# A change to a kernel

A Trainium2 kernel in raw Bass. Each change is traced through the code before it is run; then its result is given, and at the end why.

## The inputs

From the reference program:

~~~python
kernel_name = 'mk_xattn_ffn_d1_seqx_r4_d9d9d3'
~~~

The reference program's inputs, by name, type and shape:

~~~text
x: float32 [16, 256, 512]
ctx_2048: float32 [16, 256, 512]
L0_ffn_gate_up_packed: int32 [2816, 64]
L0_ffn_gate_up_scales: float16 [4, 2816]
L0_ffn_down_packed: int32 [512, 176]
L0_ffn_down_scales: float16 [11, 512]
~~~

## The kernel

This version passes the check below. Parts that the changes do not touch are left out, as marked.

~~~python
import concourse.bass as bass
from concourse import mybir
from contextlib import ExitStack
F32 = mybir.dt.float32
F32R = mybir.dt.float32r
F16 = mybir.dt.float16
F8 = mybir.dt.float8e4
U32 = mybir.dt.uint32
ALU = mybir.AluOpType
ACT = mybir.ActivationFunctionType
AXIS_X = mybir.AxisListType.X
P = 128
ROWS_PER_BATCH = 256
J = ROWS_PER_BATCH // P
RT = 2 * J
LN_EPS = 1e-5
RMS_EPS = 1e-6
WEIGHT_UNIT = 64.0
XN2_UNIT = 1024.0
def xattn_ffn_kernel(nc, x, ctx_in, gu_packed, gu_scales, dn_packed, dn_scales, out):
    B, S, D = x.shape
    I = dn_scales.shape[0] * P
    G = D // P
    T = I // P
    WG = P // 8
    MACROS = B // 2
    MACRO_ROWS = RT * P
    x_rows = x.rearrange("b s d -> (b s) d")
    ctx_rows = ctx_in.rearrange("b s d -> (b s) d")
    out_rows = out.rearrange("b s d -> (b s) d")
    GROUP_SUMS = T * 2 * G
    HALF_SUMS = GROUP_SUMS // 2
    GU_CHUNKS = [(0, 4), (4, 8), (8, 11)]
    DN_CHUNKS = [(0, 4), (4, 8), (8, 11)]
    CHUNK_WORDS = 2 * 4 * D // 8
    es = ExitStack()
    with es:
        def sb(name, shape, dt):
            return es.enter_context(nc.sbuf_tensor(name, shape, dt))
        def sem(name):
            return es.enter_context(nc.semaphore(name))
        gateupT = sb("gateupT", [P, G, 2, I], F16)
        with ExitStack() as scratch:
            def tmp(name, shape, dt):
                return scratch.enter_context(nc.sbuf_tensor(name, shape, dt))
            gu_words = tmp("gu_words", [P, 2 * T, D // 8], U32)
            gu_raised = tmp("gu_raised", [P, 2, CHUNK_WORDS], U32)
            gu_magnitudes = tmp("gu_magnitudes", [P, 2, 2, CHUNK_WORDS], U32)
            gu_codes = tmp("gu_codes", [P, 2 * T * (D // 8), 2], U32)
        down_hi = sb("down_hi", [P, T, D], F32R)
        down_lo = sb("down_lo", [P, T, D], F32R)
        gu_scale = sb("gu_scale", [P, G, 2, T], F32)
        dn_scale = sb("dn_scale", [P, G, T], F32)
        ident32 = sb("ident32", [P, P], F32)
        ident16 = sb("ident16", [P, P], F16)
        nibble_ident = sb("nibble_ident", [P, P], F16)
        minus_half = sb("minus_half", [P, RT], F32)
        x_sb = [sb(f"x_sb{b}", [P, J, D], F32) for b in range(2)]
        ctx_sb = [sb(f"ctx_sb{b}", [P, J, D], F32) for b in range(2)]
        xn_hi = sb("xn_hi", [P, J, D], F32R)
        xn_lo = sb("xn_lo", [P, J, D], F32R)
        ctx_hi = sb("ctx_hi", [P, J, D], F32R)
        ctx_lo = sb("ctx_lo", [P, J, D], F32R)
        work = sb("work", [P, 2, D], F32)
        exp_hi = sb("exp_hi", [P, G, D], F32R)
        exp_lo = sb("exp_lo", [P, G, D], F32R)
        ctxT_hi = sb("ctxT_hi", [P, G, ROWS_PER_BATCH], F32R)
# ... lines 68 to 81 left out
        sq_sum = sb("sq_sum", [P, RT], F32)
        mean_sq = sb("mean_sq", [P, RT], F32)
        inv_rms = sb("inv_rms", [P, RT], F32)
        with ExitStack() as scratch:
            def tmp(name, shape, dt):
                return scratch.enter_context(nc.sbuf_tensor(name, shape, dt))
            dn_words = tmp("dn_words", [P, G, I // 8], U32)
            dn_raised = tmp("dn_raised", [P, 2, CHUNK_WORDS], U32)
            dn_magnitudes = tmp("dn_magnitudes", [P, 2, 2, CHUNK_WORDS], U32)
            dn_codes = tmp("dn_codes", [P, G * (I // 8), 2], U32)
            diag = tmp("diag", [P, 2, G, 4, P], F16)
            gu_scale_rows = tmp("gu_scale_rows", [G * 2 * T, P], F16)
            gu_scale_mixed = tmp("gu_scale_mixed", [G * 2 * T, P], F16)
            dn_scale_rows = tmp("dn_scale_rows", [T, D], F16)
        part_a = sb("part_a", [P, 2, MACRO_ROWS], F32)
        part_b = sb("part_b", [P, 2, MACRO_ROWS], F32)
        gate_up = sb("gate_up", [P, 2, MACRO_ROWS], F32)
        tanh_g = sb("tanh_g", [P, MACRO_ROWS], F32)
        h = sb("h", [P, MACRO_ROWS], F32)
        HBUF = 2
        h_hi = sb("h_hi", [P, HBUF, MACRO_ROWS], F32R)
        h_lo = sb("h_lo", [P, HBUF, MACRO_ROWS], F32R)
        x2_cur = sb("x2_cur", [P, RT, D], F32)
        square = sb("square", [P, D], F16)
        def is_first(m):
            return isinstance(m, int) and m == 0
        psD = [es.enter_context(nc.psum_tensor(f"psD{i}", [P, D], F32)) for i in range(RT)]
        psG = [es.enter_context(nc.psum_tensor(f"psG{i}", [P, D], F32)) for i in range(3)]
        psA = es.enter_context(nc.psum_tensor("psA", [P, D], F32))
        SUM_USES = GROUP_SUMS + G - 1
        def bank(a, b, i):
            if is_first(a):
                return ([psA, psG[2]] if b == 0 else [psG[0], psG[1]])[i]
            return psA
        def sum_bank(m, t, n):
            return psG[(m * SUM_USES + t * 2 * G + n) % 3]
        def turn_bank(a, k):
            return psG[(a * SUM_USES - (G - 1) + k) % 3] if k < G - 1 else psA
        x_in = [sem(f"x_in{b}") for b in range(2)]
        ctx_loaded = [sem(f"ctx_loaded{b}") for b in range(2)]
        gu_words_in = sem("gu_words_in")
        dn_words_in = sem("dn_words_in")
        scales_in = sem("scales_in")
        x2_copied = sem("x2_copied")
        out_stored = sem("out_stored")
        ident_made = sem("ident_made")
        orders_mixed = sem("orders_mixed")
        scales_turned = sem("scales_turned")
        scales_ready = sem("scales_ready")
        bits_masked = sem("bits_masked")
        decoded = sem("decoded")
        weights_turned = sem("weights_turned")
        gu_copied = sem("gu_copied")
        down_hi_done = sem("down_hi_done")
        down_lo_done = sem("down_lo_done")
        diag_made = sem("diag_made")
        ln1_stats = sem("ln1_stats")
        ln1_aggr = sem("ln1_aggr")
        ln1_var = sem("ln1_var")
# ... lines 141 to 180 left out
        def later(count):
            return not isinstance(count, int) or count > 0
        def mixed(t):
            return t.rearrange("p (w b h) -> p w h b", b=4, h=2)
        def unmixed(t):
            return t.rearrange("p (w h b) -> p w h b", h=2, b=4)
        def words_of(c):
            if c < len(GU_CHUNKS):
                t0, t1 = GU_CHUNKS[c]
                return gu_words[:, :, :].rearrange("p (k t) w -> p k (t w)", k=2)[:, :, t0 * 64:t1 * 64]
            g0, g1 = DN_CHUNKS[c - len(GU_CHUNKS)]
            return dn_words[:, :, g0 * WG:g1 * WG]
        def codes_of(c, half):
            if c < len(GU_CHUNKS):
                t0, t1 = GU_CHUNKS[c]
                codes = gu_codes[:, :, :].rearrange("p (k n) h -> p k n h", k=2)
                return codes[:, :, t0 * 64:t1 * 64, half]
            g0, g1 = DN_CHUNKS[c - len(GU_CHUNKS)]
            codes = dn_codes[:, :, :].rearrange("p (o n) h -> p o n h", o=G)
            return codes[:, :, g0 * WG:g1 * WG, half]
        def raised_of(c):
            return (gu_raised if c < len(GU_CHUNKS) else dn_raised)[:, c % 2, :]
        def magnitudes_of(c, half):
            return (gu_magnitudes if c < len(GU_CHUNKS) else dn_magnitudes)[:, c % 2, half, :]
        def gu_group(k, t, g):
            at = (k * T + t) * (D // 8) + g * WG
            return gu_codes[:, at:at + WG, :].rearrange("p w h -> p (w h)").bitcast(F8)
        def dn_group(o, g):
            at = o * (I // 8) + g * WG
            return dn_codes[:, at:at + WG, :].rearrange("p w h -> p (w h)").bitcast(F8)
        def down_users(m, t):
            before = t - HBUF if t >= HBUF else max(u for u in range(T) if u % HBUF == t % HBUF) - T
            return m * (T * RT) + (before + 1) * RT
        @block.sync
        def _(sp):
            def load_x(a, b):
                sp.dma_start(x_sb[b][:, :, :],
                             x_rows[bass.ds(a * MACRO_ROWS + b * ROWS_PER_BATCH, ROWS_PER_BATCH), :]
                             .rearrange("(j p) d -> p j d", p=P)).then_inc(x_in[b], 16)
            def load_ctx(a, b):
                sp.dma_start(ctx_sb[b][:, :, :],
                             ctx_rows[bass.ds(a * MACRO_ROWS + b * ROWS_PER_BATCH, ROWS_PER_BATCH), :]
                             .rearrange("(j p) d -> p j d", p=P)).then_inc(ctx_loaded[b], 16)
            def store(m):
                sp.wait_ge(final_done, m * RT + RT)
                sp.dma_start(out_rows[bass.ds(m * MACRO_ROWS, MACRO_ROWS), :].rearrange("(r p) d -> p r d", p=P),
                             x2_cur[:, :, :]).then_inc(out_stored, 16)
            def copy_x2(m):
                if later(m * 16):
                    sp.wait_ge(out_stored, m * 16)
                sp.wait_ge(x2_done, m * RT + RT)
                sp.dma_start(x2_cur[:, :, :], x2_new[:, :, :]).then_inc(x2_copied, 16)
            def next_loads(a):
                for b in range(2):
                    sp.wait_ge(x2_done, a * RT + J * (b + 1))
                    load_x(a + 1, b)
                sp.wait_ge(xn2_turned, a * G + G)
                for b in range(2):
                    load_ctx(a + 1, b)
# ... lines 240 to 264 left out
        def _(pe):
            def three_passes(bank, stationary, moving, first, last):
                (s_hi, s_lo), (m_hi, m_lo) = stationary, moving
                nc.tensor.matmul(bank, s_hi, m_hi, start=first, stop=False)
                nc.tensor.matmul(bank, s_lo, m_hi, start=False, stop=False)
                return nc.tensor.matmul(bank, s_hi, m_lo, start=False, stop=last)
            def scores(a, b, e):
                q = a * 2 + b
                pe.wait_ge(xn_lo_done, q * J + J)
                pe.wait_ge(ctx_lo_done, q * J + J)
                if is_first(a):
                    if e >= 2:
                        pe.wait_ge(exp_done, q * G + e - 1)
                elif e > 0:
                    pe.wait_ge(exp_done, q * G + e)
                elif b == 0:
                    pe.wait_ge(xT_lo_done, a * G)
                else:
                    pe.wait_ge(x2_done, q * J)
                for j in range(J):
                    last = three_passes(bank(a, b, e % 2)[:, :],
                                        (ctx_hi[:, j, e * P:(e + 1) * P], ctx_lo[:, j, e * P:(e + 1) * P]),
                                        (xn_hi[:, j, :], xn_lo[:, j, :]), j == 0, j == J - 1)
                last.then_inc(scores_done, 1)
            def turn_ctx(a, b, pair):
                q = a * 2 + b
                if is_first(a):
                    pe.wait_ge(exp_done, q * G + 3 + pair)
                elif pair == 0:
                    pe.wait_ge(exp_done, q * G + G)
                else:
                    pe.wait_ge(ctxT_lo_done, q * G + 2)
                if is_first(a) and b == 0 and pair == 0:
                    pe.wait_ge(ident_made, 4)
                for k in range(2):
                    for j in range(J):
                        e = 2 * pair + k
                        last = nc.tensor.transpose(bank(a, b, pair)[:, (k * J + j) * P:(k * J + j + 1) * P],
                                                   ctx_sb[b][:, j, e * P:(e + 1) * P], ident32[:, :])
                last.then_inc(ctx_turned, 1)
            def mix(a, b, j, e):
                q = a * 2 + b
                if e == 0:
                    pe.wait_ge(ctxT_lo_done, q * G + G)
                    pe.wait_ge(exp_lo_done, q * G + G)
                    if j > 0 and not is_first(a):
                        pe.wait_ge(x2_done, q * J + j)
                last = three_passes(bank(a, b, j)[:, :],
                                    (ctxT_hi[:, e, j * P:(j + 1) * P], ctxT_lo[:, e, j * P:(j + 1) * P]),
                                    (exp_hi[:, e, :], exp_lo[:, e, :]), e == 0, e == G - 1)
                if e == G - 1:
                    last.then_inc(mix_done, 1)
            def turn_xn2(a):
                pe.wait_ge(xn2_done, a * RT + RT)
                for k in range(G):
# ... lines 320 to 324 left out
                    for rt in range(RT):
                        last = nc.tensor.transpose(turn_bank(a, k)[:, rt * P:(rt + 1) * P],
                                                   ctx_sb[rt // J][:, rt % J, k * P:(k + 1) * P], ident32[:, :])
                    last.then_inc(xn2_turned, 1)
            def group_sum(m, t, n):
                k, g = n // G, n % G
# ... lines 331 to 341 left out
                nc.tensor.matmul(sum_bank(m, t, n)[:, :], w, xT_hi[:, g, :], start=True, stop=False)
                nc.tensor.matmul(sum_bank(m, t, n)[:, :], w, xT_lo[:, g, :], start=False, stop=True).then_inc(group_sums, 1)
            def down(m, t, rt):
                if rt == 0:
                    pe.wait_ge(h_lo_done, m * T + t + 1)
                if t == 0:
                    if later(m * RT - RT + rt + 1):
                        pe.wait_ge(final_done, m * RT - RT + rt + 1)
                if is_first(m) and t == 0 and rt == 0:
                    pe.wait_ge(down_lo_done, T)
                cols = slice(rt * P, (rt + 1) * P)
                three_passes(psD[rt][:, :], (h_hi[:, t % HBUF, cols], h_lo[:, t % HBUF, cols]),
                             (down_hi[:, t, :], down_lo[:, t, :]), t == 0, t == T - 1).then_inc(down_done, 1)
            def turn_scales():
                pe.wait_ge(scales_in, 32)
                pe.wait_ge(orders_mixed, 2)
                nc.tensor.matmul(psD[0][:, 0:G * 2 * T], gu_scale_mixed[:, :], ident16[0:G * 2 * T, 0:G * 2 * T],
                                 start=True, stop=True).then_inc(scales_turned, 1)
                for o in range(G):
                    last = nc.tensor.matmul(psD[1][:, o * T:(o + 1) * T], dn_scale_rows[:, o * P:(o + 1) * P],
                                            ident16[0:T, 0:T], start=True, stop=True)
                last.then_inc(scales_turned, 1)
            def turn_weights(c):
                pe.wait_ge(decoded, 2 * c + 2)
                if c == 0:
                    pe.wait_ge(scales_ready, 2)
                if c < len(GU_CHUNKS):
                    t0, t1 = GU_CHUNKS[c]
                    for i in range(2 * (t1 - t0)):
                        use = 2 * t0 + i
                        k, t = i // (t1 - t0), t0 + i % (t1 - t0)
                        if later(use - RT + 1):
                            pe.wait_ge(gu_copied, use - RT + 1)
                        for g in range(G):
                            last = nc.tensor.matmul(psD[use % RT][:, g * P:(g + 1) * P], gu_group(k, t, g),
                                                    nibble_ident[:, :], start=True, stop=True)
                        last.then_inc(weights_turned, 1)
                else:
                    g0, g1 = DN_CHUNKS[c - len(GU_CHUNKS)]
                    pe.wait_ge(diag_made, c - len(GU_CHUNKS) + 1)
                    for g in range(g0, g1):
                        use = 2 * T + g
                        if use - RT < 2 * T:
                            pe.wait_ge(gu_copied, use - RT + 1)
                        else:
                            pe.wait_ge(down_lo_done, g - RT + 1)
                        for o in range(G):
                            last = nc.tensor.matmul(psD[use % RT][:, o * P:(o + 1) * P], dn_group(o, g),
                                                    diag[:, (c - len(GU_CHUNKS)) % 2, o, g - g0, :],
                                                    start=True, stop=True)
                        last.then_inc(weights_turned, 1)
            def ffn(m, attend):
                first = is_first(m)
# ... lines 395 to 578 left out
                group_sum(m, 10, 7)
                down(m, 8, 1)
                down(m, 8, 2)
                if attend:
                    turn_xn2(m + 1)
                down(m, 8, 3)
            turn_scales()
            scores(0, 0, 0)
            scores(0, 0, 1)
            scores(0, 0, 2)
            turn_weights(0)
            scores(0, 0, 3)
            turn_ctx(0, 0, 0)
            turn_ctx(0, 0, 1)
            turn_weights(1)
            mix(0, 0, 0, 0)
            mix(0, 0, 0, 1)
            mix(0, 0, 0, 2)
            mix(0, 0, 0, 3)
            mix(0, 0, 1, 0)
            mix(0, 0, 1, 1)
# ... lines 600 to 628 left out
        def _(dve):
            def layer_norm_stats(src, mean_var, stats, names, q):
                stats_sem, aggr_sem = names
                for j in range(J):
                    nc.vector.bn_stats(stats[:, j, :], src(j)).then_inc(stats_sem, 1)
                dve.wait_ge(stats_sem, q * J + J)
                for j in range(J):
                    nc.vector.bn_aggr(mean_var[:, j, :], stats[:, j, :]).then_inc(aggr_sem, 1)
            def ln1(a, b):
                dve.wait_ge(x_in[b], a * 16 + 16)
                layer_norm_stats(lambda j: x_sb[b][:, j, :], mv1[:, J * b:J * b + J, :],
                                 bn[:, 0, J * b:J * b + J, :], (ln1_stats, ln1_aggr), a * 2 + b)
            def normalise1(a, b, j):
                q = a * 2 + b
                dve.wait_ge(rstd1_done, q + 1)
                if later(q * G):
                    dve.wait_ge(exp_lo_done, q * G)
                nc.vector.tensor_scalar(work[:, j, :], x_sb[b][:, j, :], mv1[:, J * b + j, 0:1],
                                        rstd1[:, J * b + j:J * b + j + 1],
                                        ALU.subtract, ALU.mult).then_inc(xn_done, 1)
            def maximum(a, b, e):
                q = a * 2 + b
                dve.wait_ge(scores_done, q * G + e + 1)
                nc.vector.tensor_reduce(neg_max[:, e:e + 1], bank(a, b, e % 2)[:, :], AXIS_X, ALU.max,
                                        negate=True).then_inc(max_done, 1)
            def inverse_sums(a, b):
                q = a * 2 + b
                dve.wait_ge(exp_done, q * G + G)
                nc.vector.reciprocal(inv_sum[:, :], exp_sum[:, :]).then_inc(inv_sum_done, 1)
            def split_ctxT(a, b, pair):
                q = a * 2 + b
                dve.wait_ge(ctx_turned, q * 2 + pair + 1)
                if pair == 0:
                    dve.wait_ge(inv_sum_done, q + 1)
                    if later(q * J):
                        dve.wait_ge(mix_done, q * J)
                dve.wait_ge(ctxT_hi_done, q * G + 2 * pair + 2)
                for k in range(2):
                    e = 2 * pair + k
                    nc.vector.scalar_tensor_tensor(out=ctxT_lo[:, e, :], in0=bank(a, b, pair)[:, k * 256:(k + 1) * 256],
                                                   scalar=inv_sum[:, e:e + 1], in1=ctxT_hi[:, e, :].bitcast(F32),
                                                   op0=ALU.mult, op1=ALU.subtract).then_inc(ctxT_lo_done, 1)
            def residual(a, b, j):
                q = a * 2 + b
                dve.wait_ge(mix_done, q * J + j + 1)
                if later(a * 16):
                    dve.wait_ge(x2_copied, a * 16)
                nc.vector.tensor_tensor(x2_new[:, J * b + j, :], bank(a, b, j)[:, :], x_sb[b][:, j, :],
                                        ALU.add).then_inc(x2_done, 1)
            def ln2(a, b):
                q = a * 2 + b
                dve.wait_ge(x2_done, q * J + J)
                layer_norm_stats(lambda j: x2_new[:, J * b + j, :], mv2[:, J * b:J * b + J, :],
                                 bn[:, 1, J * b:J * b + J, :], (ln2_stats, ln2_aggr), q)
            def normalise2(a, b, j):
                q = a * 2 + b
                dve.wait_ge(rstd2_done, q + 1)
                rt = J * b + j
                nc.vector.tensor_scalar(unmixed(ctx_sb[b][:, j, :]), mixed(x2_new[:, rt, :]), mv2[:, rt, 0:1],
                                        rstd2[:, rt:rt + 1], ALU.subtract, ALU.mult).then_inc(xn2_done, 1)
            def split_xT(a):
                for k in range(G):
                    dve.wait_ge(xT_hi_done, a * G + k + 1)
                    nc.vector.tensor_tensor(xT_lo[:, k, :], turn_bank(a, k)[:, :], xT_hi[:, k, :],
                                            ALU.subtract).then_inc(xT_lo_done, 1)
            def scale_odd(m, t, n):
                k, g = n // G, n % G
                half = m * HALF_SUMS + (t * 8 + n) // 2
                dve.wait_ge(group_sums, m * GROUP_SUMS + t * 8 + n + 1)
                dve.wait_ge(even_scaled, half + 1)
                part = (part_a if g == 1 else part_b)[:, k, :]
                nc.vector.scalar_tensor_tensor(out=part, in0=sum_bank(m, t, n)[:, :], scalar=gu_scale[:, g, k, t:t + 1],
                                               in1=part, op0=ALU.mult, op1=ALU.add).then_inc(odd_scaled, 1)
            def silu(m, t):
                dve.wait_ge(tanh_done, m * T + t + 1)
                if later(m * T + t):
                    dve.wait_ge(h_lo_done, m * T + t)
                nc.vector.scalar_tensor_tensor(out=h[:, :], in0=tanh_g[:, :], scalar=1.0, in1=gate_up[:, 0, :],
                                               op0=ALU.add, op1=ALU.mult).then_inc(silu_done, 1)
            def times_up(m, t):
                dve.wait_ge(gate_up_done, m * (2 * T) + 2 * t + 2)
                dve.wait_ge(silu_done, m * T + t + 1)
                nc.vector.tensor_tensor(h[:, :], h[:, :], gate_up[:, 1, :], ALU.mult).then_inc(h_done, 1)
            def mean_squares(m):
                dve.wait_ge(squares_done, m * RT + RT)
                nc.vector.tensor_scalar(mean_sq[:, :], sq_sum[:, :], 1.0 / D, RMS_EPS, ALU.mult,
                                        ALU.add).then_inc(mean_sq_done, 1)
            def last_mean_square(rt):
                dve.wait_ge(squares_done, (MACROS - 1) * RT + rt + 1)
                nc.vector.tensor_scalar(mean_sq[:, rt:rt + 1], sq_sum[:, rt:rt + 1], 1.0 / D, RMS_EPS, ALU.mult,
                                        ALU.add).then_inc(mean_sq_done, 1)
            def finish(m, rt):
                last = isinstance(m, int) and m == MACROS - 1
                dve.wait_ge(inv_rms_done, m + 1 + (rt if last else 0))
                dve.wait_ge(x2_copied, m * 16 + 16)
                nc.vector.scalar_tensor_tensor(out=x2_cur[:, rt, :], in0=psD[rt][:, :], scalar=inv_rms[:, rt:rt + 1],
                                               in1=x2_cur[:, rt, :], op0=ALU.mult, op1=ALU.add).then_inc(final_done, 1)
            def mix_orders():
                dve.wait_ge(ident_made, 4)
                nc.vector.tensor_copy(unmixed(nibble_ident[:, :]), mixed(ident16[:, :])).then_inc(orders_mixed, 1)
                dve.wait_ge(scales_in, 32)
                nc.vector.tensor_copy(unmixed(gu_scale_mixed[:, :]), mixed(gu_scale_rows[:, :])).then_inc(orders_mixed, 1)
            def decode(c):
                dve.wait_ge(gu_words_in if c < len(GU_CHUNKS) else dn_words_in, 16)
                words = words_of(c)
                a, n = words.shape[1], words.shape[2]
                def view(t):
                    return t[:, 0:a * n].rearrange("p (a n) -> p a n", a=a)
                if later(2 * c - 2):
                    dve.wait_ge(decoded, 2 * c - 2)
                nc.vector.tensor_scalar(view(raised_of(c)), words, 4, None,
                                        ALU.logical_shift_left).then_inc(bits_masked, 1)
                nc.vector.tensor_scalar(view(magnitudes_of(c, 0)), words, 2, 0x1C1C1C1C,
                                        ALU.logical_shift_left, ALU.bitwise_and).then_inc(bits_masked, 1)
                nc.vector.tensor_scalar(view(magnitudes_of(c, 1)), words, 2, 0x1C1C1C1C,
                                        ALU.logical_shift_right, ALU.bitwise_and).then_inc(bits_masked, 1)
                dve.wait_ge(bits_masked, 3 * c + 2)
                nc.vector.scalar_tensor_tensor(out=codes_of(c, 0), in0=view(raised_of(c)), scalar=0x80808080,
                                               in1=view(magnitudes_of(c, 0)), op0=ALU.bitwise_and,
                                               op1=ALU.bitwise_or).then_inc(decoded, 1)
                dve.wait_ge(bits_masked, 3 * c + 3)
                nc.vector.scalar_tensor_tensor(out=codes_of(c, 1), in0=words, scalar=0x80808080,
                                               in1=view(magnitudes_of(c, 1)), op0=ALU.bitwise_and,
                                               op1=ALU.bitwise_or).then_inc(decoded, 1)
            def down_rest(c, k):
                g0, g1 = DN_CHUNKS[c]
                for g in range(g0 + 2 * k, min(g0 + 2 * k + 2, g1)):
                    use = 2 * T + g
                    dve.wait_ge(down_hi_done, g + 1)
                    nc.vector.scalar_tensor_tensor(out=down_lo[:, g, :], in0=psD[use % RT][:, :], scalar=WEIGHT_UNIT,
                                                   in1=down_hi[:, g, :].bitcast(F32), op0=ALU.mult,
                                                   op1=ALU.subtract).then_inc(down_lo_done, 1)
            def gate_up_scales():
                dve.wait_ge(scales_turned, 1)
                turned = psD[0][:, 0:G * 2 * T].rearrange("p (g k t) -> p g k t", g=G, k=2)
                for k in range(2):
                    last = nc.vector.tensor_scalar(gu_scale[:, :, k, :], turned[:, :, k, :], (0.5 if k else 1.0) / XN2_UNIT, None,
                                                   ALU.mult)
                last.then_inc(scales_ready, 1)
            def down_scales():
                dve.wait_ge(scales_turned, 2)
                nc.vector.tensor_copy(dn_scale[:, :, :].rearrange("p o g -> p (o g)"),
                                      psD[1][:, 0:G * T]).then_inc(scales_ready, 1)
            def ffn(m, attend):
                first = is_first(m)
                if not first:
                    times_up(m - 1, 10)
                scale_odd(m, 0, 1)
                scale_odd(m, 0, 3)
                if attend:
                    ln1(m + 1, 0)
                scale_odd(m, 0, 5)
                scale_odd(m, 0, 7)
# ... lines 782 to 904 left out
                silu(m, 10)
                if attend:
                    split_xT(m + 1)
            ln1(0, 0)
            normalise1(0, 0, 0)
            mix_orders()
            normalise1(0, 0, 1)
            ln1(0, 1)
            down_scales()
            decode(0)
            maximum(0, 0, 0)
            decode(1)
            gate_up_scales()
            maximum(0, 0, 1)
            decode(2)
            maximum(0, 0, 2)
            maximum(0, 0, 3)
            inverse_sums(0, 0)
            split_ctxT(0, 0, 0)
            split_ctxT(0, 0, 1)
            normalise1(0, 1, 0)
            normalise1(0, 1, 1)
            decode(3)
            decode(4)
            maximum(0, 1, 0)
            residual(0, 0, 0)
            maximum(0, 1, 1)
# ... lines 932 to 964 left out
        def _(act):
            def xn_high(a, b, j):
                q = a * 2 + b
                if later(q * G):
                    act.wait_ge(scores_done, q * G)
                act.wait_ge(xn_done, q * J + j + 1)
                nc.scalar.activation(xn_hi[:, j, :], work[:, j, :], ACT.Copy).then_inc(xn_hi_done, 1)
            def var_1(a, b):
                q = a * 2 + b
                act.wait_ge(ln1_aggr, q * J + J)
                nc.scalar.activation(var1[:, J * b:J * b + J], mv1[:, J * b:J * b + J, 1], ACT.Copy, bias=D * LN_EPS,
                                     scale=float(D)).then_inc(ln1_var, 1)
            def var_2(a, b):
                q = a * 2 + b
                act.wait_ge(ln2_aggr, q * J + J)
                nc.scalar.activation(var2[:, J * b:J * b + J], mv2[:, J * b:J * b + J, 1], ACT.Copy,
                                     bias=LN_EPS / XN2_UNIT ** 2, scale=XN2_UNIT ** -2).then_inc(ln2_var, 1)
            def ctx_high(a, b, j):
                q = a * 2 + b
                act.wait_ge(ctx_loaded[b], a * 16 + 16)
                if later(q * G):
                    act.wait_ge(scores_done, q * G)
                nc.scalar.activation(ctx_hi[:, j, :], ctx_sb[b][:, j, :], ACT.Copy).then_inc(ctx_hi_done, 1)
            def exponent(a, b, e):
                q = a * 2 + b
                act.wait_ge(max_done, q * G + e + 1)
                if later(q):
                    act.wait_ge(inv_sum_done, q)
                if e < 2:
                    act.wait_ge(xn_lo_done, q * J + J)
                else:
                    act.wait_ge(exp_lo_done, q * G + e - 1)
                nc.scalar.activation(work[:, e % 2, :], bank(a, b, e % 2)[:, :], ACT.Exp, bias=neg_max[:, e:e + 1],
                                     accum_out=exp_sum[:, e:e + 1]).then_inc(exp_done, 1)
                act.wait_ge(exp_done, q * G + e + 1)
                if later(q * J):
                    act.wait_ge(mix_done, q * J)
                nc.scalar.activation(exp_hi[:, e, :], work[:, e % 2, :], ACT.Copy).then_inc(exp_hi_done, 1)
            def ctxT_high(a, b, pair):
                q = a * 2 + b
                act.wait_ge(ctx_turned, q * 2 + pair + 1)
                if pair == 0:
                    act.wait_ge(inv_sum_done, q + 1)
                    if later(q * J):
                        act.wait_ge(mix_done, q * J)
                for k in range(2):
                    e = 2 * pair + k
                    nc.scalar.activation(ctxT_hi[:, e, :], bank(a, b, pair)[:, k * 256:(k + 1) * 256], ACT.Copy,
                                         scale=inv_sum[:, e:e + 1]).then_inc(ctxT_hi_done, 1)
            def xT_high(a):
                for k in range(G):
                    act.wait_ge(xn2_turned, a * G + k + 1)
                    nc.scalar.activation(xT_hi[:, k, :], turn_bank(a, k)[:, :], ACT.Copy).then_inc(xT_hi_done, 1)
            def scale_even(m, t, n):
                k, g = n // G, n % G
                act.wait_ge(group_sums, m * GROUP_SUMS + t * 8 + n + 1)
                if later(m * (2 * T) + 2 * t + k - 1):
                    act.wait_ge(gate_up_done, m * (2 * T) + 2 * t + k - 1)
                part = (part_a if g == 0 else part_b)[:, k, :]
                nc.scalar.activation(part, sum_bank(m, t, n)[:, :], ACT.Copy, scale=gu_scale[:, g, k, t:t + 1]).then_inc(even_scaled, 1)
            def tanh(m, t):
                act.wait_ge(gate_up_done, m * (2 * T) + 2 * t + 1)
                if later(m * T + t):
                    act.wait_ge(silu_done, m * T + t)
                nc.scalar.activation(tanh_g[:, :], gate_up[:, 0, :], ACT.Tanh, scale=0.5).then_inc(tanh_done, 1)
            def h_high(m, t):
                act.wait_ge(h_done, m * T + t + 1)
                if later(down_users(m, t)):
                    act.wait_ge(down_done, down_users(m, t))
                nc.scalar.activation(h_hi[:, t % HBUF, :], h[:, :], ACT.Copy).then_inc(h_hi_done, 1)
            def squares(m, rt):
                act.wait_ge(down_done, m * (T * RT) + (T - 1) * RT + rt + 1)
                act.wait_ge(mean_sq_done, m)
                act.wait_ge(squares_done, m * RT + rt)
                nc.scalar.activation(square[:, :], psD[rt][:, :], ACT.Square,
                                     accum_out=sq_sum[:, rt:rt + 1]).then_inc(squares_done, 1)
            def copy_weights(c, k):
                if c < len(GU_CHUNKS):
                    t0, t1 = GU_CHUNKS[c]
                    for t in range(t0, t1):
                        use = 2 * t0 + k * (t1 - t0) + t - t0
                        act.wait_ge(weights_turned, use + 1)
                        nc.scalar.activation(gateupT[:, :, k, t * P:(t + 1) * P],
                                             psD[use % RT][:, :].rearrange("p (g o) -> p g o", g=G),
                                             ACT.Copy, scale=WEIGHT_UNIT).then_inc(gu_copied, 1)
                else:
                    g0, g1 = DN_CHUNKS[c - len(GU_CHUNKS)]
                    for g in range(g0 + 2 * k, min(g0 + 2 * k + 2, g1)):
                        use = 2 * T + g
                        act.wait_ge(weights_turned, use + 1)
                        nc.scalar.activation(down_hi[:, g, :], psD[use % RT][:, :], ACT.Copy,
                                             scale=WEIGHT_UNIT).then_inc(down_hi_done, 1)
            def ffn(m, attend):
                first = is_first(m)
                scale_even(m, 0, 0)
                if not first:
                    h_high(m - 1, 10)
                scale_even(m, 0, 2)
                if attend:
                    ctx_high(m + 1, 0, 0)
                scale_even(m, 0, 4)
# ... lines 1066 to 1227 left out
        def _(pool):
            def rstd_1(a, b):
                q = a * 2 + b
                pool.wait_ge(ln1_var, q + 1)
                nc.gpsimd.tensor_tensor(rstd1[:, J * b:J * b + J], var1[:, J * b:J * b + J], minus_half[:, 0:J],
                                        ALU.pow).then_inc(rstd1_done, 1)
            def rstd_2(a, b):
                q = a * 2 + b
                pool.wait_ge(ln2_var, q + 1)
                nc.gpsimd.tensor_tensor(rstd2[:, J * b:J * b + J], var2[:, J * b:J * b + J], minus_half[:, 0:J],
                                        ALU.pow).then_inc(rstd2_done, 1)
            def xn_low(a, b, j):
                q = a * 2 + b
                pool.wait_ge(xn_hi_done, q * J + j + 1)
                nc.gpsimd.tensor_tensor(xn_lo[:, j, :], work[:, j, :], xn_hi[:, j, :].bitcast(F32),
                                        ALU.subtract).then_inc(xn_lo_done, 1)
            def ctx_low(a, b, j):
                q = a * 2 + b
                pool.wait_ge(ctx_hi_done, q * J + j + 1)
                nc.gpsimd.tensor_tensor(ctx_lo[:, j, :], ctx_sb[b][:, j, :], ctx_hi[:, j, :].bitcast(F32),
                                        ALU.subtract).then_inc(ctx_lo_done, 1)
            def exp_low(a, b, e):
                q = a * 2 + b
                pool.wait_ge(exp_hi_done, q * G + e + 1)
                nc.gpsimd.tensor_tensor(exp_lo[:, e, :], work[:, e % 2, :], exp_hi[:, e, :].bitcast(F32),
                                        ALU.subtract).then_inc(exp_lo_done, 1)
            def add_parts(m, t, k):
                pool.wait_ge(odd_scaled, m * HALF_SUMS + t * G + 2 * k + 2)
                if k == 0:
                    if later(m * T + t):
                        pool.wait_ge(silu_done, m * T + t)
                else:
                    if later(m * T + t):
                        pool.wait_ge(h_done, m * T + t)
                nc.gpsimd.tensor_tensor(gate_up[:, k, :], part_a[:, k, :], part_b[:, k, :],
                                        ALU.add).then_inc(gate_up_done, 1)
            def h_low(m, t):
                pool.wait_ge(h_hi_done, m * T + t + 1)
                nc.gpsimd.tensor_tensor(h_lo[:, t % HBUF, :], h[:, :], h_hi[:, t % HBUF, :].bitcast(F32),
                                        ALU.subtract).then_inc(h_lo_done, 1)
            def inverse_rms(m):
                pool.wait_ge(mean_sq_done, m + 1)
                nc.gpsimd.tensor_tensor(inv_rms[:, :], mean_sq[:, :], minus_half[:, :], ALU.pow).then_inc(inv_rms_done, 1)
            def last_inverse_rms(rt):
                pool.wait_ge(mean_sq_done, MACROS + rt)
                nc.gpsimd.tensor_tensor(inv_rms[:, rt:rt + 1], mean_sq[:, rt:rt + 1], minus_half[:, rt:rt + 1],
                                        ALU.pow).then_inc(inv_rms_done, 1)
            def diagonals(c):
                g0, g1 = DN_CHUNKS[c]
                pool.wait_ge(scales_ready, 2)
                if c >= 2:
                    pool.wait_ge(weights_turned, 2 * T + DN_CHUNKS[c - 2][1])
                for o in range(G):
                    last = nc.gpsimd.tensor_tensor(
                        diag[:, c % 2, o, 0:g1 - g0, :], ident16[:, :].unsqueeze(1).broadcast_to([P, g1 - g0, P]),
                        dn_scale[:, o, g0:g1].unsqueeze(2).broadcast_to([P, g1 - g0, P]), ALU.mult)
                last.then_inc(diag_made, 1)
            def ffn(m, attend):
                first = is_first(m)
# ... lines 1287 to 1355 left out
                    rstd_2(m + 1, 1)
                add_parts(m, 10, 1)
            for ident in (ident32, ident16):
                made = 0 if ident is ident32 else 2
                nc.gpsimd.memset(ident[:, :], 0.0).then_inc(ident_made, 1)
                pool.wait_ge(ident_made, made + 1)
                nc.gpsimd.affine_select(out=ident[:, :], in_=ident[:, :], compare_op=ALU.not_equal, fill=1.0, base=0,
                                        pattern=[[-1, P]], channel_multiplier=1).then_inc(ident_made, 1)
            nc.gpsimd.memset(minus_half[:, :], -0.5).then_inc(ident_made, 1)
            pool.wait_ge(ident_made, 5)
            ctx_low(0, 0, 0)
            rstd_1(0, 0)
            ctx_low(0, 0, 1)
            xn_low(0, 0, 0)
            xn_low(0, 0, 1)
            exp_low(0, 0, 0)
            exp_low(0, 0, 1)
            diagonals(0)
            rstd_1(0, 1)
# ... lines 1375 to 1395 left out
_INS = ['x', 'ctx_2048', 'L0_ffn_gate_up_packed', 'L0_ffn_gate_up_scales', 'L0_ffn_down_packed', 'L0_ffn_down_scales']
_OUTS = [((16, 256, 512), 'float32')]
def kernel(**inputs):
# ... lines 1399 to 1404 left out
    for name in _INS:
# ... lines 1406 to 1409 left out
        args.append(nc.dram_tensor(f"in_{name}_dram", a.shape, _mybir.dt.from_np(a.dtype), kind="ExternalInput").ap())
    for i, (shape, dtype) in enumerate(_OUTS):
        dt = _mybir.dt.from_np(_np.dtype(dtype))
        args.append(nc.dram_tensor(f"out_{i}_dram", shape, dt, kind="ExternalOutput").ap())
# ... lines 1414 to 1418 left out
~~~

## The check

Each version is built for the chip and then run in the instruction-level simulator with its race detector on. The run must end, and the outputs must be finite and agree with the reference within bounds. A version can fail by a data race, a semaphore race, a deadlock, NaN or inf, wrong values, a read of memory that it has not written, or a refusal by the build. The simulator fills memory that was never written with NaN and refuses most reads of bytes that still belong to an earlier tile.

## Change 1, to the kernel above

~~~diff
--- before.py
+++ after.py
@@ -17,6 +17,10 @@
 RMS_EPS = 1e-6
 WEIGHT_UNIT = 64.0
 XN2_UNIT = 1024.0
+H_UNIT = 1024.0
+DOWN_TOP = 2048.0
+LEAST_SCALE = 2.0 ** -24
+EXPONENT_BITS = 0x7F800000
 def xattn_ffn_kernel(nc, x, ctx_in, gu_packed, gu_scales, dn_packed, dn_scales, out):
     B, S, D = x.shape
     I = dn_scales.shape[0] * P
@@ -47,14 +51,28 @@
             gu_raised = tmp("gu_raised", [P, 2, CHUNK_WORDS], U32)
             gu_magnitudes = tmp("gu_magnitudes", [P, 2, 2, CHUNK_WORDS], U32)
             gu_codes = tmp("gu_codes", [P, 2 * T * (D // 8), 2], U32)
-        down_hi = sb("down_hi", [P, T, D], F32R)
-        down_lo = sb("down_lo", [P, T, D], F32R)
+        down_hi = sb("down_hi", [P, T, D], F16)
+        down_lo = sb("down_lo", [P, T, D], F16)
+        part_a = sb("part_a", [P, 2, MACRO_ROWS], F32)
+        part_b = sb("part_b", [P, 2, MACRO_ROWS], F32)
         gu_scale = sb("gu_scale", [P, G, 2, T], F32)
         dn_scale = sb("dn_scale", [P, G, T], F32)
         ident32 = sb("ident32", [P, P], F32)
         ident16 = sb("ident16", [P, P], F16)
         nibble_ident = sb("nibble_ident", [P, P], F16)
         minus_half = sb("minus_half", [P, RT], F32)
+        ones_row = sb("ones_row", [1, P], F32)
+        gu_powers = sb("gu_powers", [P, G * 2 * T], U32)
+        dn_powers = sb("dn_powers", [P, G * T], U32)
+        gu_range = sb("gu_range", [P, 2, T], F32)
+        h_range = sb("h_range", [P, T], F32)
+        inv_range = sb("inv_range", [P, T], F32)
+        peaks = sb("peaks", [P, 2], F32)
+        top = sb("top", [1, 2], F32)
+        inv_top = sb("inv_top", [1, 1], F32)
+        down_unit = sb("down_unit", [P, 1], F32)
+        down_weight_unit = sb("down_weight_unit", [P, T], F32)
+        rms_eps = sb("rms_eps", [P, 1], F32)
         x_sb = [sb(f"x_sb{b}", [P, J, D], F32) for b in range(2)]
         ctx_sb = [sb(f"ctx_sb{b}", [P, J, D], F32) for b in range(2)]
         xn_hi = sb("xn_hi", [P, J, D], F32R)
@@ -93,14 +111,12 @@
             gu_scale_rows = tmp("gu_scale_rows", [G * 2 * T, P], F16)
             gu_scale_mixed = tmp("gu_scale_mixed", [G * 2 * T, P], F16)
             dn_scale_rows = tmp("dn_scale_rows", [T, D], F16)
-        part_a = sb("part_a", [P, 2, MACRO_ROWS], F32)
-        part_b = sb("part_b", [P, 2, MACRO_ROWS], F32)
         gate_up = sb("gate_up", [P, 2, MACRO_ROWS], F32)
         tanh_g = sb("tanh_g", [P, MACRO_ROWS], F32)
         h = sb("h", [P, MACRO_ROWS], F32)
         HBUF = 2
-        h_hi = sb("h_hi", [P, HBUF, MACRO_ROWS], F32R)
-        h_lo = sb("h_lo", [P, HBUF, MACRO_ROWS], F32R)
+        h_hi = sb("h_hi", [P, HBUF, MACRO_ROWS], F16)
+        h_lo = sb("h_lo", [P, HBUF, MACRO_ROWS], F16)
         x2_cur = sb("x2_cur", [P, RT, D], F32)
         square = sb("square", [P, D], F16)
         def is_first(m):
@@ -128,6 +144,10 @@
         orders_mixed = sem("orders_mixed")
         scales_turned = sem("scales_turned")
         scales_ready = sem("scales_ready")
+        range_steps = sem("range_steps")
+        dn_peak_done = sem("dn_peak_done")
+        peaks_turned = sem("peaks_turned")
+        unit_spread = sem("unit_spread")
         bits_masked = sem("bits_masked")
         decoded = sem("decoded")
         weights_turned = sem("weights_turned")
@@ -273,6 +293,10 @@
                 pe.wait_ge(xn_lo_done, q * J + J)
                 pe.wait_ge(ctx_lo_done, q * J + J)
                 if is_first(a):
+                    if b == 1 and e == 0:
+                        pe.wait_ge(range_steps, 7)
+                    if b == 1 and e == 1:
+                        pe.wait_ge(range_steps, 11)
                     if e >= 2:
                         pe.wait_ge(exp_done, q * G + e - 1)
                 elif e > 0:
@@ -361,6 +385,18 @@
                     last = nc.tensor.matmul(psD[1][:, o * T:(o + 1) * T], dn_scale_rows[:, o * P:(o + 1) * P],
                                             ident16[0:T, 0:T], start=True, stop=True)
                 last.then_inc(scales_turned, 1)
+            def turn_peaks():
+                pe.wait_ge(range_steps, 6)
+                pe.wait_ge(dn_peak_done, 2)
+                pe.wait_ge(ident_made, 4)
+                nc.tensor.matmul(psG[0][0:1, 0:P], peaks[:, 0:1], ident32[:, :], start=True, stop=True)
+                nc.tensor.matmul(psG[0][0:1, P:2 * P], peaks[:, 1:2], ident32[:, :], start=True,
+                                 stop=True).then_inc(peaks_turned, 1)
+            def spread_unit():
+                pe.wait_ge(range_steps, 10)
+                pe.wait_ge(ident_made, 6)
+                nc.tensor.matmul(psG[1][:, 0:1], ones_row[:, :], inv_top[:, :], start=True,
+                                 stop=True).then_inc(unit_spread, 1)
             def turn_weights(c):
                 pe.wait_ge(decoded, 2 * c + 2)
                 if c == 0:
@@ -585,8 +621,10 @@
             turn_scales()
             scores(0, 0, 0)
             scores(0, 0, 1)
+            turn_peaks()
             scores(0, 0, 2)
             turn_weights(0)
+            spread_unit()
             scores(0, 0, 3)
             turn_ctx(0, 0, 0)
             turn_ctx(0, 0, 1)
@@ -711,11 +749,11 @@
                 nc.vector.tensor_tensor(h[:, :], h[:, :], gate_up[:, 1, :], ALU.mult).then_inc(h_done, 1)
             def mean_squares(m):
                 dve.wait_ge(squares_done, m * RT + RT)
-                nc.vector.tensor_scalar(mean_sq[:, :], sq_sum[:, :], 1.0 / D, RMS_EPS, ALU.mult,
+                nc.vector.tensor_scalar(mean_sq[:, :], sq_sum[:, :], 1.0 / D, rms_eps[:, 0:1], ALU.mult,
                                         ALU.add).then_inc(mean_sq_done, 1)
             def last_mean_square(rt):
                 dve.wait_ge(squares_done, (MACROS - 1) * RT + rt + 1)
-                nc.vector.tensor_scalar(mean_sq[:, rt:rt + 1], sq_sum[:, rt:rt + 1], 1.0 / D, RMS_EPS, ALU.mult,
+                nc.vector.tensor_scalar(mean_sq[:, rt:rt + 1], sq_sum[:, rt:rt + 1], 1.0 / D, rms_eps[:, 0:1], ALU.mult,
                                         ALU.add).then_inc(mean_sq_done, 1)
             def finish(m, rt):
                 last = isinstance(m, int) and m == MACROS - 1
@@ -755,20 +793,62 @@
                 for g in range(g0 + 2 * k, min(g0 + 2 * k + 2, g1)):
                     use = 2 * T + g
                     dve.wait_ge(down_hi_done, g + 1)
-                    nc.vector.scalar_tensor_tensor(out=down_lo[:, g, :], in0=psD[use % RT][:, :], scalar=WEIGHT_UNIT,
-                                                   in1=down_hi[:, g, :].bitcast(F32), op0=ALU.mult,
+                    nc.vector.scalar_tensor_tensor(out=down_lo[:, g, :], in0=psD[use % RT][:, :],
+                                                   scalar=down_weight_unit[:, g:g + 1],
+                                                   in1=down_hi[:, g, :], op0=ALU.mult,
                                                    op1=ALU.subtract).then_inc(down_lo_done, 1)
+            def gate_up_ranges():
+                dve.wait_ge(scales_turned, 1)
+                nc.vector.tensor_scalar(gu_powers[:, :], psD[0][:, 0:G * 2 * T].bitcast(U32), EXPONENT_BITS, None,
+                                        ALU.bitwise_and).then_inc(range_steps, 1)
+                dve.wait_ge(range_steps, 1)
+                nc.vector.tensor_reduce(gu_range[:, :, :],
+                                        gu_powers[:, :].bitcast(F32).rearrange("p (g k t) -> p k t g", g=G, k=2), AXIS_X,
+                                        ALU.max).then_inc(range_steps, 1)
+                dve.wait_ge(range_steps, 2)
+                nc.vector.tensor_scalar(gu_range[:, :, :], gu_range[:, :, :], LEAST_SCALE, None,
+                                        ALU.max).then_inc(range_steps, 1)
+                dve.wait_ge(range_steps, 3)
+                nc.vector.tensor_tensor(h_range[:, :], gu_range[:, 0, :], gu_range[:, 1, :],
+                                        ALU.mult).then_inc(range_steps, 1)
+                dve.wait_ge(range_steps, 4)
+                nc.vector.reciprocal(inv_range[:, :], h_range[:, :]).then_inc(range_steps, 1)
+                nc.vector.tensor_reduce(peaks[:, 0:1], h_range[:, :], AXIS_X, ALU.max).then_inc(range_steps, 1)
             def gate_up_scales():
-                dve.wait_ge(scales_turned, 1)
+                dve.wait_ge(range_steps, 5)
                 turned = psD[0][:, 0:G * 2 * T].rearrange("p (g k t) -> p g k t", g=G, k=2)
-                for k in range(2):
-                    last = nc.vector.tensor_scalar(gu_scale[:, :, k, :], turned[:, :, k, :], (0.5 if k else 1.0) / XN2_UNIT, None,
-                                                   ALU.mult)
-                last.then_inc(scales_ready, 1)
+                nc.vector.tensor_scalar(gu_scale[:, :, 0, :], turned[:, :, 0, :], 1.0 / XN2_UNIT, None, ALU.mult)
+                nc.vector.scalar_tensor_tensor(out=gu_scale[:, :, 1, :], in0=turned[:, :, 1, :],
+                                               scalar=0.5 / (XN2_UNIT * H_UNIT),
+                                               in1=inv_range[:, :].unsqueeze(1).broadcast_to([P, G, T]),
+                                               op0=ALU.mult, op1=ALU.mult).then_inc(scales_ready, 1)
             def down_scales():
                 dve.wait_ge(scales_turned, 2)
+                nc.vector.tensor_scalar(dn_powers[:, :], psD[1][:, 0:G * T].bitcast(U32), EXPONENT_BITS, None,
+                                        ALU.bitwise_and).then_inc(dn_peak_done, 1)
                 nc.vector.tensor_copy(dn_scale[:, :, :].rearrange("p o g -> p (o g)"),
                                       psD[1][:, 0:G * T]).then_inc(scales_ready, 1)
+                dve.wait_ge(dn_peak_done, 1)
+                nc.vector.tensor_reduce(peaks[:, 1:2], dn_powers[:, :].bitcast(F32), AXIS_X,
+                                        ALU.max).then_inc(dn_peak_done, 1)
+            def common_unit():
+                dve.wait_ge(peaks_turned, 1)
+                nc.vector.tensor_reduce(top[:, :], psG[0][0:1, 0:2 * P].rearrange("p (k n) -> p k n", k=2), AXIS_X,
+                                        ALU.max).then_inc(range_steps, 1)
+                dve.wait_ge(range_steps, 7)
+                nc.vector.tensor_scalar(top[:, :], top[:, :], LEAST_SCALE ** 2, None, ALU.max).then_inc(range_steps, 1)
+                dve.wait_ge(range_steps, 8)
+                nc.vector.tensor_tensor(inv_top[:, :], top[:, 0:1], top[:, 1:2], ALU.mult).then_inc(range_steps, 1)
+                dve.wait_ge(range_steps, 9)
+                nc.vector.reciprocal(inv_top[:, :], inv_top[:, :]).then_inc(range_steps, 1)
+            def down_units():
+                dve.wait_ge(unit_spread, 1)
+                nc.vector.tensor_scalar(down_unit[:, :], psG[1][:, 0:1], DOWN_TOP, None, ALU.mult).then_inc(range_steps, 1)
+                dve.wait_ge(range_steps, 11)
+                nc.vector.tensor_scalar(down_weight_unit[:, :], h_range[:, :], down_unit[:, 0:1], WEIGHT_UNIT, ALU.mult,
+                                        ALU.mult).then_inc(range_steps, 1)
+                nc.vector.tensor_scalar(rms_eps[:, :], down_unit[:, :], down_unit[:, 0:1], RMS_EPS / H_UNIT ** 2,
+                                        ALU.mult, ALU.mult).then_inc(range_steps, 1)
             def ffn(m, attend):
                 first = is_first(m)
                 if not first:
@@ -911,14 +991,17 @@
             normalise1(0, 0, 1)
             ln1(0, 1)
             down_scales()
+            gate_up_ranges()
+            gate_up_scales()
             decode(0)
             maximum(0, 0, 0)
             decode(1)
-            gate_up_scales()
             maximum(0, 0, 1)
+            common_unit()
             decode(2)
             maximum(0, 0, 2)
             maximum(0, 0, 3)
+            down_units()
             inverse_sums(0, 0)
             split_ctxT(0, 0, 0)
             split_ctxT(0, 0, 1)
@@ -1049,11 +1132,13 @@
                                              ACT.Copy, scale=WEIGHT_UNIT).then_inc(gu_copied, 1)
                 else:
                     g0, g1 = DN_CHUNKS[c - len(GU_CHUNKS)]
+                    if g0 == 0 and k == 0:
+                        act.wait_ge(range_steps, 12)
                     for g in range(g0 + 2 * k, min(g0 + 2 * k + 2, g1)):
                         use = 2 * T + g
                         act.wait_ge(weights_turned, use + 1)
                         nc.scalar.activation(down_hi[:, g, :], psD[use % RT][:, :], ACT.Copy,
-                                             scale=WEIGHT_UNIT).then_inc(down_hi_done, 1)
+                                             scale=down_weight_unit[:, g:g + 1]).then_inc(down_hi_done, 1)
             def ffn(m, attend):
                 first = is_first(m)
                 scale_even(m, 0, 0)
@@ -1263,7 +1348,7 @@
                                         ALU.add).then_inc(gate_up_done, 1)
             def h_low(m, t):
                 pool.wait_ge(h_hi_done, m * T + t + 1)
-                nc.gpsimd.tensor_tensor(h_lo[:, t % HBUF, :], h[:, :], h_hi[:, t % HBUF, :].bitcast(F32),
+                nc.gpsimd.tensor_tensor(h_lo[:, t % HBUF, :], h[:, :], h_hi[:, t % HBUF, :],
                                         ALU.subtract).then_inc(h_lo_done, 1)
             def inverse_rms(m):
                 pool.wait_ge(mean_sq_done, m + 1)
@@ -1362,6 +1447,7 @@
                 nc.gpsimd.affine_select(out=ident[:, :], in_=ident[:, :], compare_op=ALU.not_equal, fill=1.0, base=0,
                                         pattern=[[-1, P]], channel_multiplier=1).then_inc(ident_made, 1)
             nc.gpsimd.memset(minus_half[:, :], -0.5).then_inc(ident_made, 1)
+            nc.gpsimd.memset(ones_row[:, :], 1.0).then_inc(ident_made, 1)
             pool.wait_ge(ident_made, 5)
             ctx_low(0, 0, 0)
             rstd_1(0, 0)
~~~

### Trace

1. The diff in order.
- New constants: H_UNIT, DOWN_TOP, LEAST_SCALE, EXPONENT_BITS.
- `down_hi`/`down_lo` and `h_hi`/`h_lo` go from F32R to F16.
- `part_a`/`part_b` move up behind `down_lo`. Small tiles are added (`ones_row`, `gu_powers`, `gu_range`, `h_range`, `peaks`, `top`, `down_unit`, `down_weight_unit`, `rms_eps` and others).
- Four new semaphores.
- PE: waits on `range_steps` in `scores(0,1,*)`, plus `turn_peaks` into psG[0] and `spread_unit` into psG[1].
- DVE: `rms_eps` as a pointer scalar, new `down_rest` operands, `gate_up_ranges`, a new `gate_up_scales`, `down_scales`, `common_unit`, `down_units`, and new calls.
- ACT: a `range_steps` wait of 12 and a pointer scale.
- Pool: `h_low` without the bitcast, and a memset of `ones_row`.

2. `range_steps` count. `gate_up_ranges` gives 1 (and), 2 (reduce), 3 (max), 4 (mult), 5 (reciprocal) and 6 (peaks). `common_unit` gives 7 to 10. `down_units` gives 11, 12 and 13. All increments come from DVE, whose queue is strict FIFO. PE waits 6, 7, 10 and 11, and ACT waits 12. Each threshold names one producer, so no other engine's increment can meet it.

3. Could the new waits deadlock? PE runs `scores(0,0,0)`, `scores(0,0,1)`, `turn_peaks`. It needs `range_steps` 6, `dn_peak_done` 2 and `ident_made` 4. DVE raises the first two before `decode(0)`, needing from PE only `scales_turned` 2, and `turn_scales()` is first on PE. `common_unit` follows `maximum(0,0,1)` and needs `peaks_turned` 1, already issued. `spread_unit` needs step 10 and comes after `turn_weights(0)`, which needs `decoded` 2 and `scales_ready` 2. DVE reaches `common_unit` without `turn_weights`. `maximum(0,0,3)` needs `scores(0,0,3)`, behind `spread_unit` on PE, and from DVE `spread_unit` needs only step 10. No cycle is visible.

4. PSUM banks. `bank(0,0,*)` is psA or psG[2], while psG[0] and psG[1] serve b == 1. `turn_peaks` writes psG[0] and the `top` reduce (step 7) reads it. `scores(0,1,0)` waits 7. `spread_unit` writes psG[1], step 11 reads it, and `scores(0,1,1)` waits 11. The second `turn_peaks` matmul clears the has_written bits of the bank's quadrant but not the data, as the Trainium skill's PSUM page says, and nothing accumulates there. psD[0] is read until `scales_ready` reaches 2, which `turn_weights(0)` awaits. The bank ordering holds.

5. Same-engine reads. `h_range` is waited by step 4 and `inv_range` by step 5. Step 11 guards `down_unit`. `down_rest` reads `down_weight_unit` after `down_hi_done`, which ACT raises only after step 12. `rms_eps` (13) has no direct wait. Its reader waits on `squares_done`, downstream of `down_lo_done` T, which later DVE instructions raised. In-order completion on that FIFO carries step 13. `ones_row` is the sixth `ident_made` increment, and `spread_unit` waits 6.

6. Operand legality. The bitwise ops run on U32 input and output. The matmul pairs `down` and `h` are now both F16, and the peaks pair is fp32 with fp32. The stt in `gate_up_scales` has one PSUM tensor and one SBUF broadcast of [P, 4, 11]. The rearrange yields [P,2,11,4], reduced to [P,2,11]. No illegal operand shows.

7. Overlap of scratch. The gu scratch is 5632 + 4096 + 8192 + 11264 = 29184 B. It is now covered by down_hi 11264, down_lo 11264, part_a 4096 and part_b 4096. `down_hi` is written after `weights_turned` 2T+1, so after all gu matmuls. The part tiles are written only after group sums, which follow the weight turning on PE.

8. The dn scratch puts dn_words at 0–2816, raised to 6912, magnitudes to 15104, codes to 20736 and diag to 28928. The buffers over it are now gate_up 0–4096, tanh_g to 6144, h to 8192, h_hi to 10240, h_lo to 12288, x2_cur 12288–20480 and square to 21504. Formerly x2_cur began at 24576. Does `copy_x2(0)` then overwrite `dn_codes` before `turn_weights(5)` reads them? The copy waits on `x2_done` 4. The order of `turn_weights(5)` against `mix(0,1,1,*)` lies in omitted lines, so a race is possible but not shown.

9. Scaling algebra. The up path is multiplied by 0.5/(1024·1024·range), so h becomes real_h/(1024·h_range). `down_hi` becomes real_weight · h_range · 2048/(Htop·Dtop). The sum in psD is real_y · down_unit/1024. `rms_eps` = down_unit²·1e-6/1024² matches, so RMS normalisation cancels the factor. The partition order agrees: `h_range` comes from the mixed gate-up rows, and the partitions of the down weights follow the same code order.

10. F16 ranges of the operands. A down weight is at most 6·2·2048 = 24576, below 65504. For h, codes of rms about 3 over 512 inputs give about 70 to 100 per scale unit. The product of gate and up, halved by silu and divided by 1024, is a few units, with tails in the hundreds. Both fit.

11. Does the psD sum fit every reader? `squares` writes `square[:, :]` from `psD[rt]` with ACT.Square, and `square` stays `sb("square", [P, D], F16)`. The new sum has 1408 terms of about 4 times several thousand, so roughly sqrt(1408)·4·6000 ≈ 9e5. Its square is about 8e11, while F16 tops out at 65504, reached at |y| = 256. Before the change psD held the unscaled FFN result.

12. Could group scales spread enough to bring y below 256? That needs typical ranges some thousands of times below Htop·Dtop. Group scales of ordinary weights lie within a small factor of each other. The inputs are not printed, so this is an estimate with a large margin. `sq_sum` itself is summed from fp32 results, per the Trainium skill's page on ScalarE activation tables, so about 4e14 stays finite and the final outputs may be right. The written `square` tile still holds inf, since nothing clamps it.

13. Weighing. Semaphores, banks and operands close. Two items stay open: inf in the F16 `square` tile in the first macro, near certain by magnitude, and the moved `x2_cur` over `dn_codes`, which depends on unseen order. The first does not depend on schedule, so it ranks highest. The forecast is a non-finite value on the way, at `squares(0, 0)`.

Verdict before the run: it produces NaN or inf (chance of passing: 30 in 100).

### Result

The version passed the check.

## Why change 1 passed

A near version read memory that it had not written, or went out of bounds:

~~~text
RuntimeError: Attempt to read data for sbuf tensor peaks (id: 25) accessed memory that's potentially conflicting with
  - gu_codes (line 49, 
~~~

From that version to this one:

~~~diff
--- before.py
+++ after.py
@@ -54,4 +54,6 @@
         down_hi = sb("down_hi", [P, T, D], F16)
         down_lo = sb("down_lo", [P, T, D], F16)
+        part_a = sb("part_a", [P, 2, MACRO_ROWS], F32)
+        part_b = sb("part_b", [P, 2, MACRO_ROWS], F32)
         gu_scale = sb("gu_scale", [P, G, 2, T], F32)
         dn_scale = sb("dn_scale", [P, G, T], F32)
@@ -110,6 +112,4 @@
             gu_scale_mixed = tmp("gu_scale_mixed", [G * 2 * T, P], F16)
             dn_scale_rows = tmp("dn_scale_rows", [T, D], F16)
-        part_a = sb("part_a", [P, 2, MACRO_ROWS], F32)
-        part_b = sb("part_b", [P, 2, MACRO_ROWS], F32)
         gate_up = sb("gate_up", [P, 2, MACRO_ROWS], F32)
         tanh_g = sb("tanh_g", [P, MACRO_ROWS], F32)
~~~

The weak place is the ground under the closed scratch. `gu_words`, `gu_raised`, `gu_magnitudes` and `gu_codes` take 5632 + 4096 + 8192 + 11264 = 29184 B per partition, and the tiles declared next reuse those bytes. `gu_codes` covers 17920 to 29184 of that span.

In F32R, `down_hi` and `down_lo` covered 45056 B. In F16 they cover only 22528 B. Without the move, the constants and the new small tiles start there; by sizes alone `peaks` lands near 25312. `decode(0)` writes the chunk 0 codes for k = 1 at about 23552 to 25600, and it is issued after the `peaks` writes with no wait for `turn_peaks`, which reads them on PE. The near version's message names this pair: a read of `peaks` conflicting with `gu_codes`.

Moving `part_a` and `part_b` behind `down_lo` adds 8192 B, making 30720 B, so every small tile lies past 29184. The parts can stand there because the first `scale_even` waits on `group_sums`, whose matmuls need the turned weights. The rule, that a read must not meet another tile's bytes, comes from the task's check and the message; the byte counts come from the code.

On a chip. No chip run of this version is shown, and a pass in the simulator leaves that open.

The trace in hindsight. Steps 11 to 13 went wrong. They took "The written `square` tile still holds inf" as a failure. The printed check asks that "the outputs must be finite", and no printed line reads `square`; `mean_squares` reads `sq_sum`, which step 12 itself found finite. Whether `square` really overflowed is shown by no run, since the magnitudes rested on guessed inputs.

Step 7 listed the right four sizes but never added 11264 + 11264 + 4096 + 4096 = 30720 against 29184. It also never asked where `peaks` and the identities would fall without the parts, so the deciding line was only half seen.

Step 5 claimed in-order completion makes `rms_eps` safe. The Trainium skill's VectorE page says the DRAIN does not make a same-engine read safe with no semaphore between, but here the waits on `squares_done`, `down_done` and `down_lo_done` T stand between, so step 5's claim holds.

Step 8's second suspicion, `x2_cur` over `dn_codes`, is a real byte overlap, but the passing run reported no race on it.

To carry over. When a change narrows buffers that lie over a closed scratch, add up the bytes now covering it and check that no tile used during the scratch's life falls inside. Before calling an overflow that arises only in the F16 write of a tile, with the fp32 results finite, a failure, find a reader of that tile and check what the test requires to be finite.
